# A change to a kernel

A Trainium2 kernel in raw Bass. Each change is traced through the code before it is run; then its result is given, and at the end why.

## The inputs

From the reference program:

~~~python
kernel_name = 'mk_vit_tower_d2_tok_img768_r4_b35e6d'
~~~

The reference program's inputs, by name, type and shape:

~~~text
x: float32 [16, 96, 96, 3]
L0_tok_W_proj: float32 [768, 192]
L0_tok_b_proj: float32 [192]
L0_tok_cls_token: float32 [1, 1, 192]
L0_tok_pos_embedding: float32 [37, 192]
L0_attn_ln1_g: float32 [192]
L0_attn_ln1_b: float32 [192]
L0_attn_Wq: float32 [192, 192]
L0_attn_bq: float32 [192]
L0_attn_Wk: float32 [192, 16]
L0_attn_bk: float32 [16]
L0_attn_Wv: float32 [192, 16]
L0_attn_bv: float32 [16]
L0_attn_ln2_g: float32 [192]
L0_attn_ln2_b: float32 [192]
L0_attn_Wg: float32 [192, 8]
L0_attn_bg: float32 [8]
L0_attn_W1: float32 [8, 192, 768]
L0_attn_b1: float32 [8, 768]
L0_attn_W2: float32 [8, 768, 192]
L0_attn_b2: float32 [8, 192]
L0_ffn_w1: float32 [192, 96]
L0_ffn_b1: float32 [96]
L0_ffn_w2: float32 [96, 8]
L0_ffn_b2: float32 [8]
L0_ffn_down_w: float32 [8, 192, 256]
L0_ffn_down_b: float32 [8, 256]
L0_ffn_up_w: float32 [8, 256, 192]
L0_ffn_gamma: float32 [192]
L0_ffn_beta: float32 [192]
L1_attn_w_qkv: float32 [192, 576]
L1_attn_w_proj: float32 [192, 192]
L1_attn_b_proj: float32 [192]
L1_attn_temperature: float32 [12, 1, 1]
L1_ffn_slots: float32 [64, 192]
L1_ffn_scale: float32 [64]
L1_ffn_fc1_weight: float32 [64, 192, 768]
L1_ffn_fc1_bias: float32 [64, 768]
L1_ffn_fc2_weight: float32 [64, 768, 192]
L1_ffn_fc2_bias: float32 [64, 192]
L1_ffn_norm_weight: float32 [192]
~~~

## The kernel

This version passes the check below. Parts that the changes do not touch are left out, as marked.

~~~python
from contextlib import ExitStack
import numpy as np
import concourse.bass as bass
from concourse import mybir
F32 = mybir.dt.float32
I32 = mybir.dt.int32
ALU = mybir.AluOpType
ACT = mybir.ActivationFunctionType
X = mybir.AxisListType.X
B, IMG, PATCH, CH = 16, 96, 16, 3
D = 192
KH = D // 2
S = (IMG // PATCH) ** 2 + 1
NTOK = B * S
IPT = 3
TR = IPT * S
TT = -(-B // IPT)
NPAD = TR * TT
LAST = NTOK - (TT - 1) * TR
NH = NTOK // 2
HEADS, HD = 12, 16
HH = HEADS // 2
HW = HH * S
NE = 8
FF = 768
FT = FF // 128
DZ = 256
ZT = DZ // 128
SLOTS = 64
# ... lines 30 to 36 left out
LN_EPS = 1e-5
RT = 128
NRT = (NTOK + NE * (RT - 1)) // RT
LEVELS = -(-NTOK // RT)
CONSTS = {}
# ... lines 42 to 49 left out
def constant_table():
    c = np.zeros((128, NCONST), np.float32)
    def put(name, a):
        lo, hi = CONSTS[name]
# ... lines 54 to 62 left out
    cos, sin = np.cos(ang), np.sin(ang)
# ... lines 64 to 78 left out
def bcast(ap, axis, n):
    ap = ap.unsqueeze(axis)
    shape = list(ap.shape)
    shape[axis] = n
    return ap.broadcast_to(shape)
def vit_tower(nc, w, consts, out):
    with ExitStack() as ctx:
        def sb(name, shape, dtype=F32):
            return ctx.enter_context(nc.sbuf_tensor(name, shape, dtype))
        sems = {}
        def sem(name):
            if name not in sems:
                sems[name] = ctx.enter_context(nc.semaphore(name))
            return sems[name]
        ps = ctx.enter_context(nc.psum_tensor("ps", [128, 8, 512], F32))
# ... lines 94 to 99 left out
        def carve(which, parts, n):
            lo = at[which]
            at[which] = lo + n
            assert at[which] <= QP * 3 * FF
            return (wa, wb)[which][0:parts, lo:lo + n]
# ... lines 105 to 107 left out
        downr = carve(0, KH, 2 * 2 * DZ).rearrange("p (u k f) -> p u k f", u=2, k=2)
        upr = carve(0, 128, 2 * ZT * D).rearrange("p (u j d) -> p u j d", u=2, j=ZT)
# ... lines 110 to 117 left out
        ob = carve(1, 128, 2 * D).rearrange("p (u d) -> p u d", u=2)
        at[1] = 0
        hT = carve(1, 128, (ZT + 1) * NPAD).rearrange("p (m n) -> p m n", m=ZT + 1)
        ohT = carve(1, 128, NPAD)
        xs = carve(1, RT, 2 * D).rearrange("p (u d) -> p u d", u=2)
        xk = carve(1, KH + 1, 2 * 2 * RT).rearrange("p (u k n) -> p u k n", u=2, k=2)
        hs = carve(1, RT, 2 * FF).rearrange("p (u f) -> p u f", u=2)
# ... lines 125 to 130 stand in the diff
        ntile = carve(1, TR, 3 * NE).rearrange("p (n e) -> p n e", n=3)
        below = carve(1, TR, NE * NE).rearrange("p (a b) -> p a b", a=NE)
        owner = carve(1, 1, NRT * NE).rearrange("p (t e) -> p t e", t=NRT)
# ... lines 134 to 140 stand in the diff
            lo, hi = CONSTS[name]
            return cst[0:parts, lo:hi]
        ident = const("ident")
        h = sb("h", [TR, TT, D])
# ... lines 145 to 151 stand in the diff
        nw = sb("nw", [TR, D])
        st = sb("st", [TR, TT, 6])
        mv = sb("mv", [TR, TT, 2])
        rs = sb("rs", [TR, 8])
        ve = sb("ve", [TR, 8])
        rs2 = sb("rs2", [TR, 8])
        rs3 = sb("rs3", [TR, 8])
        m6 = sb("m6", [TR, 4, TT])
        sst = sb("sst", [SLOTS, 12])
        place = sb("place", [TR, TT], I32)
        tile_expert = sb("tile_expert", [1, NRT], I32)
        xsorted = nc.dram_tensor("xsorted", (NRT * RT, D), F32).ap()
# ... lines 164 to 176 stand in the diff
                v = v.rearrange(f"p ({' '.join(names)}) -> p {' '.join(names)}", **dict(zip(names, dims)))
            return v
        posr = share(TR, D)
        addr = share(TR, D)
# ... lines 181 to 188 stand in the diff
        b2pad = share(128, D)
        w1s = share(KH, 2, KH)
# ... lines 191 to 193 left out
        downb = share(128, 2, ZT)
        gamma = share(TR, D)
        beta = share(TR, D)
        wqkv1 = share(KH, 2, 3 * D)
        wpr1 = share(KH, 2, D)
# ... lines 199 to 206 stand in the diff
        den = share(128, 2, HEADS)
        lg = share(TR, TT, NE)
# ... lines 209 to 212 left out
        used[0] = 0
# ... lines 214 to 217 left out
        hid = share(128, FF)
# ... lines 219 to 222 left out
        mxd = share(SLOTS, 2, B)
        mxc = share(TR, 2, TT)
        disp = cmT[0:SLOTS, :]
        def load(eng, dst, src, name):
            eng.dma_start(dst, src).then_inc(sem(name), 16)
# ... lines 228 to 238 left out
        N_TOK, N_ATT0, N_SMALL = 10, 6, 23
# ... lines 240 to 242 left out
        def w2_load(sp, u, e):
# ... lines 244 to 252 stand in the diff
        def fc2_load(sp, u, q, g):
            for s in (2 * q, 2 * q + 1):
                load(sp, fc2[:, u, s * FT * D:(s + 1) * FT * D], fc2d[g, s], f"ld_fc2_{u}_{q}")
# ... lines 256 to 275 left out
        def emb_out(m, n):
            return xT[:, m, 0:NTOK].rearrange("p (b s) -> p b s", s=S)[:, :, 1:S]\
# ... lines 278 to 280 left out
        def hid_out(k, par):
# ... lines 282 to 290 stand in the diff
        @block.sync
        def _(sp):
# ... lines 293 to 324 left out
            ):
                load(sp, dst, src, "ld_small")
# ... lines 327 to 330 left out
            for u in range(2):
# ... lines 332 to 338 stand in the diff
                fc1_load(sp, 0, q, 0)
# ... lines 340 to 363 left out
                load(sp, ysorted[(NRT - 2 + u) * RT:(NRT - 1 + u) * RT], ys[:, u], f"st_sorted_{u}")
# ... lines 365 to 372 stand in the diff
            replicate_v(sp)
            gather_heads(sp)
            for u in range(2):
                sp.wait_ge(sem(f"gather{u}"), 16 * PAIRS)
            for q in range(QP):
                fc2_load(sp, 1, q, 1)
            with sp.Fori(0, NG // 2 - 1) as g2:
# ... lines 380 to 391 left out
            rows = out.rearrange("b s d -> (b s) d")
# ... lines 393 to 405 left out
        def _(pe):
            idn = ident
            def mm(o, l, r, start=True, stop=True, **k):
                return pe.matmul(o, l, r, start=start, stop=stop, **k)
            def to_features(name, src):
                for j in range(TT // 2):
                    for i in range(2):
                        tt = 2 * j + i
                        pe.wait_ge(sem("rows"), TT * NORM[name] + tt + 1)
                        for c in range(2):
                            ins = pe.transpose(ps[0:KH, j, 256 * c + TR * i:256 * c + TR * i + TR],
                                               src[:, tt, KH * c:KH * c + KH], idn[0:TR, 0:TR])
                    ins.then_inc(sem("tp"), 1)
            def attention():
                def scores(j):
                    pe.wait_ge(sem("kblk"), j + 1)
                    if j >= 3:
                        pe.wait_ge(sem("s_read"), j - 2)
                    for c in range(2):
                        for i in range(2):
                            b = 2 * j + i
# ... lines 427 to 437 stand in the diff
                    for g in range(4):
# ... lines 439 to 444 stand in the diff
                        pe.wait_ge(sem("o_ready"), j - 1)
                    for g in range(4):
                        for i in range(2):
                            n = (64, S)[i]
                            ins = mm(ps[64 * i:64 * i + n, 5 + j % 2, 51 * g:51 * g + 51],
# ... lines 450 to 455 stand in the diff
                for v in range(2):
# ... lines 457 to 467 left out
                if k >= 1:
                    embed(pe, mm, k - 1)
            embed(pe, mm, KT - 1)
            pe.wait_ge(sem("emb_cols"), 4)
            for j in range(TT // 2):
                for i in range(2):
                    for c in range(2):
# ... lines 475 to 495 stand in the diff
                for k in range(2):
                    ins = mm(ps[0:TR, 6, NE * tt:NE * tt + NE], xT[:, k, TR * tt:TR * tt + TR], wg0[:, k, :],
# ... lines 498 to 501 left out
            mm(ps[0:TR, 5, 0:(TT + 1) * NE], before, oh[:].rearrange("p t e -> p (t e)"), True, False,
# ... lines 503 to 520 left out
            def tile_pair(p, last):
                for u in range(2):
# ... lines 523 to 525 left out
                    for n in range(2):
                        for k in range(2):
                            rows = KH + 1 - k
# ... lines 529 to 555 left out
            to_features("ffn", a)
            pe.wait_ge(sem("cols"), 3 * TURN["ffn"] + 3)
            for n in range(2):
                for k in range(2):
                    ins = mm(ps[0:KH, 6 + n, 0:NH], w1s[:, k, :], xT[:, k, NH * n:NH * n + NH], k == 0, k == 1)
            ins.then_inc(sem("router_mm"), 1)
            pe.wait_ge(sem("router_h"), 2)
# ... lines 563 to 580 stand in the diff
                        if tt >= 2:
                            pe.wait_ge(sem("ffn_y"), e * TT + tt)
# ... lines 583 to 591 stand in the diff
                for k in range(2):
                    ins = mm(ps[0:TR, 4 + tt // 2, D * (tt % 2):D * (tt % 2) + D], xT[:, k, TR * tt:TR * tt + TR],
# ... lines 594 to 608 left out
            for u in range(2):
                pe.wait_ge(sem(f"gather{u}"), 16 * PAIRS)
# ... lines 611 to 616 left out
            pe.wait_ge(sem("cols"), 3 * TURN["proj"] + 3)
            for tt in range(TT):
                for k in range(2):
                    ins = mm(ps[0:TR, 5 + tt // 2, D * (tt % 2):D * (tt % 2) + D], xT[:, k, TR * tt:TR * tt + TR],
# ... lines 621 to 623 left out
            to_features("tok", t)
            pe.wait_ge(sem("cols"), 3 * TURN["tok"] + 3)
# ... lines 626 to 637 stand in the diff
                ins = pe.transpose(ps[0:TR, 6, SLOTS * tt:SLOTS * tt + SLOTS], disp[:, TR * tt:TR * tt + TR],
                                   idn[0:SLOTS, 0:SLOTS])
# ... lines 640 to 655 left out
            with pe.Fori(0, NG // 2) as g2:
                for u in range(2):
# ... lines 658 to 662 left out
                    for q in range(QP):
                        pe.wait_ge(sem(f"ld_fc1_{u}_{q}"), g2 * 16 + 16)
# ... lines 665 to 676 left out
                    pe.wait_ge(sem("hid"), g * 2 + 2)
# ... lines 678 to 684 left out
                    for q in range(QP):
                        pe.wait_ge(sem(f"ld_fc2_{u}_{q}"), g2 * 32 + 32)
# ... lines 687 to 704 left out
                self.eng.wait_ge(self.sem, self.n)
# ... lines 706 to 720 stand in the diff
                                      ALU.subtract, ALU.mult).then_inc(sem("rows"), 1)
                dve.wait_ge(sem("rows"), TT * NORM[name] + TT)
            def attention():
                def before(j):
                    dve.wait_ge(sem("s_mm"), j + 1)
                    v = ps[:, j % 3, 0:HEADS * S].rearrange("p (h n) -> p h n", h=HEADS)
                    o = sc[:, j % 3, :].rearrange("p (h n) -> p h n", h=HEADS)
# ... lines 728 to 732 left out
                    dve.tensor_tensor(o, o, bcast(mx[:, j % 2, :], 2, S), ALU.subtract).then_inc(sem("s_sub"), 1)
                def after(j):
                    dve.wait_ge(sem("o_mm"), j + 1)
                    v = ps[0:101, 5 + j % 2, 0:204].rearrange("p (h d) -> p h d", h=HEADS)
                    step(dve.reciprocal(den[0:101, j % 2, :], v[:, :, HD:HD + 1].rearrange("p h o -> p (h o)")))
                    if j >= 2:
                        dve.wait_ge(sem(f"gather{j % 2}"), 32 * (j // 2))
                    dve.tensor_tensor(ob[0:101, j % 2, :].rearrange("p (h d) -> p h d", h=HEADS), v[:, :, 0:HD],
# ... lines 741 to 750 stand in the diff
            def first_max(src, mask):
                step(dve.tensor_reduce(m6[:, 0, :], src[:], X, ALU.max))
                step(dve.tensor_tensor(mask, src[:], bcast(m6[:, 0, :], 2, NE), ALU.is_equal))
                step(dve.tensor_tensor(key[:], mask, bcast(const("rev", TR), 1, TT), ALU.mult))
                step(dve.tensor_reduce(m6[:, 0, :], key[:], X, ALU.max))
                step(dve.tensor_tensor(mask, key[:], bcast(m6[:, 0, :], 2, NE), ALU.is_equal))
# ... lines 757 to 772 left out
            for j in range(TT // 2):
                dve.wait_ge(sem("emb_tp"), j + 1)
                ins = dve.tensor_tensor(h[:, 2 * j:2 * j + 2, :],
# ... lines 776 to 781 stand in the diff
            step(dve.tensor_tensor(sst[:, 8:9], sst[:, 6:7], sst[:, 6:7], ALU.mult))
# ... lines 783 to 799 stand in the diff
                    dve.wait_ge(sem("ld_att0"), 16 * N_ATT0)
                dve.tensor_tensor(qkv[:, 2 * j:2 * j + 2, :],
                                  ps[0:TR, 3 + j, 0:448].rearrange("p (i d) -> p i d", i=2),
                                  bcast(bqkv0[:], 1, 2), ALU.add).then_inc(sem("qkv0"), 1)
# ... lines 804 to 823 stand in the diff
            dve.wait_ge(sem("s0_exp"), 1)
            step(dve.tensor_scalar(s0[:, 1], s0[:, 0], float(HEADS), None, ALU.mult))
            step(dve.reciprocal(s0[:, 1], s0[:, 1]))
            step(dve.scalar_tensor_tensor(out=s0[:, 0], in0=s0[:, 0], scalar=float(HEADS), in1=s0[:, 1],
                                          op0=ALU.mult, op1=ALU.mult))
# ... lines 829 to 834 stand in the diff
            first_max(lg, oh1)
            dve.tensor_scalar(oh[:, TT - 1, :], oh[:, TT - 1, :], const("valid", TR), None, ALU.mult)\
# ... lines 837 to 839 left out
            step(dve.tensor_tensor(count, bcast(total, 2, LEVELS), bcast(const("level", TR), 1, NE), ALU.is_gt))
            step(dve.tensor_reduce(ntile[:, 0, :], count, X, ALU.add))
# ... lines 842 to 858 left out
            dve.tensor_copy(ohT[0:NE, 4 * TR:NPAD], ps[0:NE, 3, 0:2 * TR]).then_inc(sem("ohT"), 1)
# ... lines 860 to 873 left out
            def experts(name, gates):
                with dve.Fori(0, NE // 2) as e2:
                    for u in range(2):
# ... lines 877 to 881 left out
                        for tt in range(TT):
                            dve.wait_ge(sem(f"{name}_y_mm"), e * TT + (tt + 1))
                            dve.scalar_tensor_tensor(out=a[:, tt, :], in0=ps[0:TR, 4 + tt % 2, 0:D],
                                                     scalar=gcol[:, u, tt:tt + 1], in1=a[:, tt, :],
# ... lines 886 to 894 stand in the diff
            step(dve.tensor_reduce(m6[:, 0, :], lg[:], X, ALU.max))
            dve.tensor_tensor(lg[:], lg[:], bcast(m6[:, 0, :], 2, NE), ALU.subtract).then_inc(sem("router_sub"), 1)
            dve.wait_ge(sem("router_exp"), 1)
            step(dve.tensor_reduce(m6[:, 0, :], lg[:], X, ALU.add))
            step(dve.reciprocal(m6[:, 1, :], m6[:, 0, :]))
            step(dve.tensor_tensor(lg[:], lg[:], bcast(m6[:, 1, :], 2, NE), ALU.mult))
# ... lines 901 to 912 left out
            dve.tensor_tensor(gate[:], oh1, bcast(m6[:, 1, :], 2, NE), ALU.mult).then_inc(sem("ffn_y"), 1)
            step(dve.tensor_tensor(h[:], h[:], bcast(beta[:], 1, TT), ALU.add))
            experts("ffn", gate)
            stats(a).then_inc(sem("var"), 1)
            dve.wait_ge(sem("var"), VARIANCE["u"] + 1)
# ... lines 918 to 921 left out
            dve.wait_ge(sem("rstd"), ROOT["u"] + 1)
# ... lines 923 to 933 left out
            for j in range(TT // 2):
                dve.wait_ge(sem("proj_mm"), j + 1)
                ins = dve.tensor_tensor(h[:, 2 * j:2 * j + 2, :], h[:, 2 * j:2 * j + 2, :],
                                        ps[0:TR, 5 + j, 0:2 * D].rearrange("p (i d) -> p i d", i=2), ALU.add)
            step(ins)
            stats(h).then_inc(sem("var"), 1)
            dve.wait_ge(sem("var"), VARIANCE["tok0"] + 1)
            for tt in range(TT):
                dve.scalar_tensor_tensor(out=a[:, tt, :], in0=h[:, tt, :], scalar=mv[:, tt, 0:1], in1=nw[:],
# ... lines 943 to 948 stand in the diff
            dve.wait_ge(sem("rows"), TT * NORM["tok"] + TT)
            dve.wait_ge(sem("squares"), TT)
# ... lines 951 to 965 stand in the diff
            cps = ps[0:TR, 3, 0:TT * SLOTS].rearrange("p (t s) -> p t s", t=TT)
            step(dve.tensor_reduce(mxc[:, 0, :], cps, X, ALU.max))
            dve.tensor_tensor(comb[:], cps, bcast(mxc[:, 0, :], 2, SLOTS), ALU.subtract).then_inc(sem("comb_sub"), 1)
            dve.wait_ge(sem("disp_exp"), 1)
            dd = by_image(disp[:, 0:NTOK])
            step(dve.tensor_reduce(mxd[:, 0, :], dd, X, ALU.add))
            step(dve.reciprocal(mxd[:, 1, :], mxd[:, 0, :]))
            dve.tensor_tensor(dd, dd, bcast(mxd[:, 1, :], 2, S), ALU.mult).then_inc(sem("disp"), 1)
# ... lines 974 to 976 left out
            dve.tensor_tensor(comb[:], comb[:], bcast(mxc[:, 1, :], 2, SLOTS), ALU.mult).then_inc(sem("comb"), 1)
            dve.wait_ge(sem("disp_tp"), 1)
            dve.tensor_tensor(dmt[:], bcast(ps[0:TR, 6, 0:TT * SLOTS].rearrange("p (t s) -> p t s", t=TT), 2, IPT),
                              bcast(bcast(const("vmask", TR), 1, TT), 3, SLOTS), ALU.mult).then_inc(sem("dm"), 1)
# ... lines 981 to 998 left out
        def _(act):
            def columns(name, affine=None):
                for j in range(TT // 2):
                    act.wait_ge(sem("tp"), 3 * TURN[name] + j + 1)
                    lo, hi = 2 * TR * j, 2 * TR * j + 2 * TR
                    if affine is None:
                        act.activation(xT[:, :, lo:hi], ps[0:KH, j, :].rearrange("p (c n) -> p c n", c=2)[:, :, 0:2 * TR],
                                       ACT.Copy).then_inc(sem("cols"), 1)
# ... lines 1007 to 1010 left out
                    ins.then_inc(sem("cols"), 1)
            def attention():
                def values(j):
                    if j >= 2:
                        act.wait_ge(sem("o_mm"), j - 1)
                    for x in range(IPT):
                        ins = act.activation(
                            vblk[:, j % 2, :, 17 * x:17 * x + HD],
                            vrep[:, 2 * j:2 * j + 2, :].rearrange("p i (g n) -> p (i g) n", g=4)[:, :, HD * x:HD * x + HD],
                            ACT.Identity, scale=const("vmask", TR)[:, x:x + 1])
                    ins.then_inc(sem("vblk"), 1)
                def exps(j):
                    act.wait_ge(sem("s_sub"), j + 1)
                    act.activation(sc[:, j % 3, :], sc[:, j % 3, :], ACT.Exp, scale=HD ** -0.5).then_inc(sem("exp"), 1)
                act.wait_ge(sem("v_ones"), 1)
                act.wait_ge(sem("vrep"), 16 * 9)
                values(0)
# ... lines 1028 to 1041 stand in the diff
                    act.wait_ge(sem("patches_tp"), 2 * (k - 4) + 2)
                act.activation(rows_of(k), xin[:, 2 * k:2 * k + 2].rearrange("p r v c -> p v r c"), ACT.Copy)\
                    .then_inc(sem("patches_rows1"), 1)
                for kk in (k - 1, k):
                    act.wait_ge(sem("patches_tp"), 2 * kk + 2)
                    act.activation(patT[:, kk, 288:576], ps[0:KH, (2 * kk + 1) % 4, 0:288], ACT.Copy)\
# ... lines 1048 to 1050 left out
            for n in range(2):
                act.activation(emb_out(1, n), emb_in(1, n), ACT.Copy).then_inc(sem("emb_cols"), 1)
# ... lines 1053 to 1055 left out
            act.activation(s0[:, 0], s0[:, 0], ACT.Exp, scale=HD ** -0.5).then_inc(sem("s0_exp"), 1)
# ... lines 1057 to 1084 left out
            for n in range(2):
                act.activation(rT[:, NH * n:NH * n + NH], ps[0:KH, 6 + n, 0:NH], ACT.Gelu, bias=b1s[:, 0:1])\
# ... lines 1087 to 1089 left out
            with act.Fori(0, NE // 2) as e2:
                for u in range(2):
                    e = e2 * 2 + u
# ... lines 1093 to 1099 stand in the diff
                act.wait_ge(sem("qk1_mm"), q + 1)
                dst = (qT, kT)[q // 4]
                act.activation(dst[:, q // 2 % 2, NH * (q % 2):NH * (q % 2) + NH], ps[0:KH, q % 4, 0:NH], ACT.Copy)\
# ... lines 1103 to 1105 left out
            for tt in range(TT):
                act.wait_ge(sem("centred"), tt + 1)
# ... lines 1108 to 1113 stand in the diff
            act.activation(comb[:], comb[:], ACT.Exp).then_inc(sem("comb_exp"), 1)
            for c in range(3):
                act.wait_ge(sem("y_mm"), c + 1)
                act.activation(ycmp[64:128, c], ps[64:128, c, :].rearrange("p (b j) -> p j b", b=B), ACT.Copy)\
                    .then_inc(sem("y_copied"), 1)
            with act.Fori(0, NG) as g:
                act.wait_ge(sem("fc1_used"), g + 2)
                for n in range(2):
                    act.activation(hid[:, 384 * n:384 * n + 384], ps[:, n, 0:384], ACT.Gelu).then_inc(sem("hid"), 1)
                act.wait_ge(sem("cm_tp"), g + 2)
                act.activation(cmT[:, 3 * TR:NPAD], ps[:, 4, 0:3 * TR], ACT.Copy).then_inc(sem("cmT"), 1)
                act.wait_ge(sem("hidT_tp"), g * 2 + 2)
                for par in range(2):
                    act.activation(hid_out(1, par), hid_in(1, par), ACT.Copy).then_inc(sem("hidT"), 1)
        @block.gpsimd
        def _(pool):
# ... lines 1130 to 1135 stand in the diff
                if floor:
                    step(ins)
                    ins = pool.tensor_scalar(out_, out_, 1e5, None, ALU.min)
                ins.then_inc(sem("rstd"), 1)
            def keys():
                for j in range(B // 2):
                    if j >= 2:
                        pool.wait_ge(sem("s_mm"), j - 1)
                    for i in range(2):
                        b = 2 * j + i
                        for c in range(2):
                            ins = pool.tensor_tensor(kblk[:, j % 2, c, i, :].rearrange("p (x n) -> p x n", x=HH),
                                                     bcast(kT[:, c, S * b:S * b + S], 1, HH),
                                                     bcast(const("kmask", KH), 2, S), ALU.mult)
                    ins.then_inc(sem("kblk"), 1)
            plus = (LN_EPS, None, ALU.add)
            pool.memset(xT[:], 0.0)
            pool.memset(b2pad[:], 0.0)
            pool.memset(oh[:, TT, :], 0.0)
# ... lines 1155 to 1175 stand in the diff
            pool.wait_ge(sem("place"), 1)
            for tt in range(TT):
# ... lines 1178 to 1182 left out
            for tt in range(TT):
# ... lines 1184 to 1190 stand in the diff
            pool.tensor_copy(vblk[:].rearrange("p u n (x c) -> p (u n) x c", x=IPT)[:, :, :, HD],
# ... lines 1192 to 1206 stand in the diff
            pool.wait_ge(sem("y_copied"), 6)
            with pool.Fori(0, NG // 2) as g2:
# ... lines 1209 to 1230 left out
def kernel(**inputs):
# ... lines 1232 to 1239 left out
    table = constant_table()
# ... lines 1241 to 1246 left out
~~~

## The check

Each version is built for the chip and then run in the instruction-level simulator with its race detector on. The run must end, and the outputs must be finite and agree with the reference within bounds. A version can fail by a data race, a semaphore race, a deadlock, NaN or inf, wrong values, a read of memory that it has not written, or a refusal by the build. The simulator fills memory that was never written with NaN and refuses most reads of bytes that still belong to an earlier tile. The race detector takes semaphore waits and drains, with what follows from them, as order. Queue order serves between TensorE's matmuls and transposes, except in the row-tile case below; on another engine it does not order a compute instruction's write after an earlier compute instruction's read, whatever the distance. It also counts as data races, when nothing orders them, two engines on one PSUM bank and 32-partition quadrant, reads included; two matmuls from different row tiles of one tiling mode into one bank and quadrant; and two Pool instructions in which different Q7 cores both read or both write the same 16 partitions, the cores being counted from each operand's start partition. A wait on an engine's compute instruction covers its earlier compute instructions. Most reads of SBUF or PSUM bytes last written under another tensor's name are refused, padding included.

## Change 1, to the kernel above

~~~diff
--- before.py
+++ after.py
@@ -125,6 +125,7 @@
         hk = carve(1, 128, 2 * FT * RT).rearrange("p (u m n) -> p u m n", u=2, m=FT)
         ys = carve(1, RT, 2 * D).rearrange("p (u d) -> p u d", u=2)
         zeros = carve(1, RT, NRT // 2 * D)
+        krot, ktmp, kq = (carve(1, TR, TT * HD).rearrange("p (t d) -> p t d", t=TT) for _ in range(3))
         order = carve(1, TR, 2 * TR)
         before, ones = order[:, 0:TR], order[:, TR:2 * TR]
         count = carve(1, TR, NE * LEVELS).rearrange("p (e l) -> p e l", e=NE)
@@ -134,7 +135,7 @@
         owned = carve(1, 1, NRT)
         prow = carve(1, TR, TT * NE).rearrange("p (t e) -> p t e", t=TT)
         psum_row = carve(1, TR, TT)
-        zT = hT[:, 0:ZT, :]
+        zT = (hT[:, 0:ZT, :], hs.rearrange("p u f -> p (u f)")[:, 0:ZT * NPAD].rearrange("p (m n) -> p m n", m=ZT))
         rT = hT[0:KH, ZT, :]
         cst = sb("cst", [128, NKEEP])
         def const(name, parts=128):
@@ -145,7 +146,7 @@
         a = sb("a", [TR, TT, D])
         t = sb("t", [TR, TT, D])
         xT = sb("xT", [KH, 2, NPAD])
-        slT = sb("slT", [KH, 2, SLOTS])
+        slT = sb("slT", [KH, 2, 2 * SLOTS])
         slots = sb("slots", [SLOTS, D])
         slsc = sb("slsc", [SLOTS, 1])
         lnv = sb("lnv", [KH, 4, 2])
@@ -164,13 +165,13 @@
         ysorted = nc.dram_tensor("ysorted", (NRT * RT, D), F32).ap()
         fb1 = sb("fb1", [128, 2, FF])
         fb2 = sb("fb2", [128, 2, D])
-        shared = sb("shared", [128, 8416])
+        shared = sb("shared", [128, 8288])
         used = [0]
         def share(parts, *dims):
             n = int(np.prod(dims))
             lo = used[0]
             used[0] += n
-            assert used[0] <= 8416, used[0]
+            assert used[0] <= 8288, used[0]
             v = shared[0:parts, lo:lo + n]
             names = "abcd"[:len(dims)]
             if len(dims) > 1:
@@ -181,8 +182,6 @@
         wqkv0 = share(KH, 2, D + 2 * HD)
         bqkv0 = share(TR, D + 2 * HD)
         qkv = share(TR, TT, D + 2 * HD)
-        krot = share(TR, TT, HD)
-        ktmp = share(TR, TT, HD)
         s0 = share(TR, 2, TT, HEADS)
         wg0 = share(KH, 2, NE)
         bg0 = share(TR, NE)
@@ -199,8 +198,6 @@
         bpr1 = share(TR, D)
         temp = share(128, HEADS)
         dmask = share(128, HEADS, S)
-        rtmp = share(TR, TT, D)
-        used[0] -= TT * D
         sc = share(128, 3, HEADS * S)
         pT = share(TR, 2, 512)
         mx = share(128, 2, HEADS)
@@ -244,9 +241,10 @@
             load(sp, w2r[:, u], w2d[bass.ds(e, 1)].rearrange("o p m d -> p (o m) d"), f"ld_w2_{u}")
         def expert_of(sp, tile):
             return sp.value_load(tile_expert[0:1, bass.ds(tile, 1)], min_val=0, max_val=NE - 1)
-        def ffn_load(sp, u, e):
+        def down_load(sp, u, e):
             load(sp, downr[:, u], downd[e], f"ld_down_{u}")
             load(sp, downb[:, u], downbd[e], f"ld_down_{u}")
+        def up_load(sp, u, e):
             load(sp, upr[:, u], upd[e], f"ld_up_{u}")
         def fc1_load(sp, u, q, g):
             load(sp, fc1[:, u, q * 3 * FF:(q + 1) * 3 * FF], fc1d[g, q], f"ld_fc1_{u}_{q}")
@@ -282,9 +280,10 @@
             return hidT[:, 3 * k:3 * k + 3, par, :].rearrange("p m (q two b) -> p m q two b", q=QP, two=2)[:, :, :, par, :]
         def hid_in(k, par):
             return ps[:, 3 + k, 0:384].rearrange("p (m q two b) -> p m q two b", m=3, q=QP, two=2)[:, :, :, par, :]
-        NORM = {n: i for i, n in enumerate(("in0", "ln1", "ln2", "ffn", "ln3", "tok"))}
-        ROOT = {n: i for i, n in enumerate(("slots", "in0", "ln1", "ln2", "ffn", "u", "ln3", "tok0", "tok"))}
-        VARIANCE = {n: i for i, n in enumerate(("slots", "in0", "ln2", "ffn", "u", "ln3", "tok0"))}
+        NORM = {n: i for i, n in enumerate(("ln1", "ln2", "ffn", "ln3", "tok"))}
+        ROOT = {n: i for i, n in enumerate(("ln1", "in0", "slots", "ln2", "ffn", "u", "ln3", "tok0", "tok"))}
+        VARIANCE = {n: i for i, n in enumerate(("in0", "slots", "ln2", "ffn", "u", "ln3", "tok0"))}
+        VARIANCE["ln1"] = VARIANCE["in0"]
         TURN = {n: i for i, n in enumerate(("ln1", "ln2", "ffn", "ln3", "proj", "tok"))}
         PAIRS = B // 2
         block = ctx.enter_context(nc.Block())
@@ -332,7 +331,8 @@
                 load(sp, xsorted[u * NRT // 2 * RT:(u + 1) * NRT // 2 * RT].rearrange("(k p) d -> p k d", p=RT),
                      zeros.rearrange("p (k d) -> p k d", d=D), f"st_sorted_{u}")
             for u in range(2):
-                ffn_load(sp, u, u)
+                down_load(sp, u, u)
+                up_load(sp, u, u)
             for u in range(2):
                 bias_load(sp, u, u)
             for q in range(QP):
@@ -365,8 +365,10 @@
             with sp.Fori(0, NE // 2 - 1) as e2:
                 for u in range(2):
                     e = e2 * 2 + u
-                    sp.wait_ge(sem("ffn_y_mm"), TT * e + TT)
-                    ffn_load(sp, u, e + 2)
+                    sp.wait_ge(sem("ffn_z"), e * 4 + 4)
+                    down_load(sp, u, e + 2)
+                    sp.wait_ge(sem("ffn_y_mm"), e * TT + TT)
+                    up_load(sp, u, e + 2)
             sp.wait_ge(sem("ffn_y_mm"), TT * NE)
             for q in range(QP):
                 fc1_load(sp, 1, q, 1)
@@ -427,11 +429,7 @@
                             ins = mm(ps[64 * i:64 * i + 64, j % 3, HW * c:HW * c + HW],
                                      qT[:, c, S * b:S * b + 64], kblk[:, j % 2, c, i, :])
                     ins.then_inc(sem("s_mm"), 1)
-                scores(0)
-                scores(1)
-                for j in range(PAIRS):
-                    if j + 2 < PAIRS:
-                        scores(j + 2)
+                def transposes(j):
                     pe.wait_ge(sem("exp"), j + 1)
                     if j >= 2:
                         pe.wait_ge(sem("pT"), j - 1)
@@ -439,6 +437,7 @@
                         ins = pe.transpose(ps[0:TR, 3 + j % 2, 128 * g:128 * g + 128],
                                            sc[:, j % 3, TR * g:TR * g + TR], idn)
                     ins.then_inc(sem("pT_mm"), 1)
+                def outputs(j):
                     pe.wait_ge(sem("pT"), j + 1)
                     pe.wait_ge(sem("vblk"), j + 1)
                     if j >= 2:
@@ -450,6 +449,15 @@
                                      pT[:, j % 2, 128 * g + 64 * i:128 * g + 64 * i + n],
                                      vblk[:, j % 2, 4 * i + g, :])
                     ins.then_inc(sem("o_mm"), 1)
+                scores(0)
+                scores(1)
+                for j in range(PAIRS + 1):
+                    if j + 2 < PAIRS:
+                        scores(j + 2)
+                    if j < PAIRS:
+                        transposes(j)
+                    if j >= 1:
+                        outputs(j - 1)
             pe.wait_ge(sem("ld_cst"), 16)
             pe.wait_ge(sem("ld_wproj"), 16)
             for k in range(KT):
@@ -475,21 +483,21 @@
                         ins = pe.transpose(ps[0:TR, j, D * i + KH * c:D * i + KH * c + KH],
                                            xT[:, c, TR * (2 * j + i):TR * (2 * j + i) + TR], idn[0:KH, 0:KH])
                 ins.then_inc(sem("emb_tp"), 1)
+            to_features("ln1", t)
+            pe.wait_ge(sem("cols"), 3 * TURN["ln1"] + 3)
+            pe.wait_ge(sem("ld_att0"), 16 * N_ATT0)
+            W3 = D + 2 * HD
+            for tt in range(TT):
+                for k in range(2):
+                    ins = mm(ps[0:TR, 3 + tt // 2, W3 * (tt % 2):W3 * (tt % 2) + W3],
+                             xT[:, k, TR * tt:TR * tt + TR], wqkv0[:, k, :], k == 0, k == 1)
+                if tt % 2:
+                    ins.then_inc(sem("qkv0_mm"), 1)
             pe.wait_ge(sem("slots_rows"), 1)
             for c in range(2):
                 ins = pe.transpose(ps[0:KH, 7, SLOTS * c:SLOTS * c + SLOTS], slots[:, KH * c:KH * c + KH],
                                    idn[0:SLOTS, 0:SLOTS])
             ins.then_inc(sem("slots_tp"), 1)
-            to_features("ln1", t)
-            pe.wait_ge(sem("cols"), 3 * TURN["ln1"] + 3)
-            pe.wait_ge(sem("ld_att0"), 16 * N_ATT0)
-            W3 = D + 2 * HD
-            for tt in range(TT):
-                for k in range(2):
-                    ins = mm(ps[0:TR, 3 + tt // 2, W3 * (tt % 2):W3 * (tt % 2) + W3],
-                             xT[:, k, TR * tt:TR * tt + TR], wqkv0[:, k, :], k == 0, k == 1)
-                if tt % 2:
-                    ins.then_inc(sem("qkv0_mm"), 1)
             to_features("ln2", t)
             pe.wait_ge(sem("cols"), 3 * TURN["ln2"] + 3)
             for tt in range(TT):
@@ -563,18 +571,21 @@
             for tt in range(TT):
                 ins = mm(ps[0:TR, 6, NE * tt:NE * tt + NE], rT[:, TR * tt:TR * tt + TR], w2s[:])
             ins.then_inc(sem("logits_mm"), 1)
-            pe.wait_ge(sem("ffn_y"), 1)
-            with pe.Fori(0, NE // 2) as e2:
+            def hidden(u, e2, after):
+                pe.wait_ge(sem(f"ld_down_{u}"), e2 * 32 + 32)
+                if after is not None:
+                    pe.wait_ge(sem("ffn_z"), after)
+                for j in range(ZT):
+                    for n in range(2):
+                        for k in range(2):
+                            ins = mm(ps[:, 2 * j + n, 0:NH], downr[:, u, k, j:DZ:ZT], xT[:, k, NH * n:NH * n + NH],
+                                     k == 0, k == 1)
+                        ins.then_inc(sem("ffn_z_mm"), 1)
+            def expert_pair(e2, last):
                 for u in range(2):
                     e = e2 * 2 + u
-                    pe.wait_ge(sem(f"ld_down_{u}"), e2 * 32 + 32)
-                    for j in range(ZT):
-                        for n in range(2):
-                            q = 2 * j + n
-                            for k in range(2):
-                                ins = mm(ps[:, q, 0:NH], downr[:, u, k, j:DZ:ZT], xT[:, k, NH * n:NH * n + NH],
-                                         k == 0, k == 1)
-                            ins.then_inc(sem("ffn_z_mm"), 1)
+                    if not (last and u):
+                        hidden(1 - u, e2 + u, e * 4 + 4)
                     pe.wait_ge(sem("ffn_z"), e * 4 + 4)
                     pe.wait_ge(sem(f"ld_up_{u}"), e2 * 16 + 16)
                     for tt in range(TT):
@@ -583,9 +594,13 @@
                         else:
                             pe.wait_ge(sem("ffn_y"), e * TT + 1)
                         for j in range(ZT):
-                            ins = mm(ps[0:TR, 4 + tt % 2, 0:D], zT[:, j, TR * tt:TR * tt + TR], upr[:, u, j, :],
+                            ins = mm(ps[0:TR, 4 + tt % 2, 0:D], zT[u][:, j, TR * tt:TR * tt + TR], upr[:, u, j, :],
                                      j == 0, j == ZT - 1)
                         ins.then_inc(sem("ffn_y_mm"), 1)
+            hidden(0, 0, None)
+            with pe.Fori(0, NE // 2 - 1) as e2:
+                expert_pair(e2, False)
+            expert_pair(NE // 2 - 1, True)
             to_features("ln3", t)
             pe.wait_ge(sem("cols"), 3 * TURN["ln3"] + 3)
             for tt in range(TT):
@@ -626,12 +641,12 @@
             pe.wait_ge(sem("slT"), 1)
             for n in range(2):
                 for k in range(2):
-                    ins = mm(ps[0:SLOTS, 4 + n, 0:NH], slT[:, k, :], xT[:, k, NH * n:NH * n + NH], k == 0, k == 1)
-            ins.then_inc(sem("disp_mm"), 1)
-            for tt in range(TT):
-                for k in range(2):
-                    ins = mm(ps[0:TR, 3, SLOTS * tt:SLOTS * tt + SLOTS], xT[:, k, TR * tt:TR * tt + TR],
-                             slT[:, k, :], k == 0, k == 1)
+                    ins = mm(ps[:, 4 + n, 0:NH], slT[:, k, :], xT[:, k, NH * n:NH * n + NH], k == 0, k == 1)
+                ins.then_inc(sem("disp_mm"), 1)
+            pe.wait_ge(sem("logits"), 2)
+            for tt in range(TT):
+                ins = pe.transpose(ps[0:TR, 3, SLOTS * tt:SLOTS * tt + SLOTS], hid[0:SLOTS, TR * tt:TR * tt + TR],
+                                   idn[0:SLOTS, 0:SLOTS])
             ins.then_inc(sem("comb_mm"), 1)
             pe.wait_ge(sem("disp"), 1)
             for tt in range(TT):
@@ -706,15 +721,16 @@
         @block.vector
         def _(dve):
             step = Steps(dve, "dve_step")
-            def stats(src):
-                for tt in range(TT):
-                    ins = dve.bn_stats(st[:, tt, :], src[:, tt, :])
-                step(ins)
+            def stats(src, done=False):
+                if not done:
+                    for tt in range(TT):
+                        ins = dve.bn_stats(st[:, tt, :], src[:, tt, :])
+                    step(ins)
                 for tt in range(TT):
                     ins = dve.bn_aggr(mv[:, tt, :], st[:, tt, :])
                 return ins
-            def normalise(name, src, dst):
-                stats(src).then_inc(sem("var"), 1)
+            def normalise(name, src, dst, done=False):
+                stats(src, done).then_inc(sem("var"), 1)
                 dve.wait_ge(sem("rstd"), ROOT[name] + 1)
                 for tt in range(TT):
                     dve.tensor_scalar(dst[:, tt, :], src[:, tt, :], mv[:, tt, 0:1], rs[:, tt:tt + 1],
@@ -741,10 +757,11 @@
                                       bcast(den[0:101, j % 2, :], 2, HD), ALU.mult).then_inc(sem("o_ready"), 1)
                 before(0)
                 before(1)
-                for j in range(PAIRS):
+                for j in range(PAIRS + 1):
                     if j + 2 < PAIRS:
                         before(j + 2)
-                    after(j)
+                    if j >= 1:
+                        after(j - 1)
                 for u in range(2):
                     dve.wait_ge(sem(f"gather{u}"), 16 * PAIRS)
             oh1 = oh[:, 0:TT, :]
@@ -776,6 +793,16 @@
                                         ps[0:TR, j, 0:2 * D].rearrange("p (i d) -> p i d", i=2),
                                         bcast(posr[:], 1, 2), ALU.add)
             step(ins)
+            stats(h).then_inc(sem("var"), 1)
+            dve.wait_ge(sem("var"), VARIANCE["in0"] + 1)
+            dve.wait_ge(sem("rstd"), ROOT["ln1"] + 1)
+            for tt in range(TT):
+                dve.tensor_scalar(t[:, tt, :], h[:, tt, :], mv[:, tt, 0:1], rs2[:, tt:tt + 1],
+                                  ALU.subtract, ALU.mult).then_inc(sem("rows"), 1)
+            dve.wait_ge(sem("rstd"), ROOT["in0"] + 1)
+            for tt in range(TT):
+                dve.tensor_scalar(a[:, tt, :], h[:, tt, :], mv[:, tt, 0:1], rs[:, tt:tt + 1],
+                                  ALU.subtract, ALU.mult)
             dve.wait_ge(sem("ld_small"), 16 * N_SMALL)
             step(dve.bn_stats(sst[:, 0:6], slots[:]))
             step(dve.bn_aggr(sst[:, 6:8], sst[:, 0:6]))
@@ -783,17 +810,6 @@
             dve.tensor_tensor(sst[:, 9:10], sst[:, 8:9], sst[:, 7:8], ALU.add).then_inc(sem("var"), 1)
             step(dve.tensor_tensor(dmask[:], bcast(const("eye"), 1, HEADS), bcast(temp[:], 2, S), ALU.mult))
             step(dve.tensor_scalar(dmask[:], dmask[:], -1.0, 1.0, ALU.mult, ALU.add))
-            dve.wait_ge(sem("rstd"), ROOT["slots"] + 1)
-            dve.tensor_scalar(slots[:], slots[:], sst[:, 10:11], slsc[:, 0:1], ALU.mult, ALU.mult)\
-                .then_inc(sem("slots_rows"), 1)
-            dve.wait_ge(sem("slots_tp"), 1)
-            dve.tensor_copy(slT[:], ps[0:KH, 7, 0:2 * SLOTS].rearrange("p (c n) -> p c n", c=2))\
-                .then_inc(sem("slT"), 1)
-            normalise("in0", h, a)
-            dve.wait_ge(sem("rstd"), ROOT["ln1"] + 1)
-            for tt in range(TT):
-                dve.tensor_scalar(t[:, tt, :], h[:, tt, :], mv[:, tt, 0:1], rs2[:, tt:tt + 1],
-                                  ALU.subtract, ALU.mult).then_inc(sem("rows"), 1)
             for j in range(TT // 2):
                 dve.wait_ge(sem("qkv0_mm"), j + 1)
                 if j == 0:
@@ -804,20 +820,20 @@
             dve.wait_ge(sem("qkv0"), TT // 2)
             def heads(ap, n):
                 return ap.rearrange("p t (h e) -> p t h e", h=n)
-            def rope(src, dst, tmp, n):
-                def table(name, lo, hi):
-                    return bcast(bcast(const(name, TR)[:, lo:hi], 1, n), 1, TT)
-                half = HD // 2
-                dve.tensor_tensor(heads(dst, n), heads(src, n), table("cos", 0, HD), ALU.mult)
-                dve.tensor_tensor(heads(tmp, n)[:, :, :, 0:half], heads(src, n)[:, :, :, half:HD],
-                                  table("sin", 0, half), ALU.mult)
-                step(dve.tensor_tensor(heads(tmp, n)[:, :, :, half:HD], heads(src, n)[:, :, :, 0:half],
-                                       table("sin", half, HD), ALU.mult))
-                return dve.tensor_tensor(dst, dst, tmp, ALU.add)
-            step(rope(qkv[:, :, 0:D], t[:], rtmp, HEADS))
-            step(rope(qkv[:, :, D:D + HD], krot[:], ktmp[:], 1))
+            half = HD // 2
+            def table(name, lo, hi):
+                return bcast(const(name, TR)[:, lo:hi], 1, TT)
+            k0 = qkv[:, :, D:D + HD]
+            dve.tensor_tensor(krot, k0, table("cos", 0, HD), ALU.mult)
+            dve.tensor_tensor(ktmp[:, :, 0:half], k0[:, :, half:HD], table("sin", 0, half), ALU.mult)
+            step(dve.tensor_tensor(ktmp[:, :, half:HD], k0[:, :, 0:half], table("sin", half, HD), ALU.mult))
+            step(dve.tensor_tensor(krot, krot, ktmp, ALU.add))
+            dve.tensor_tensor(kq, krot, table("cos", 0, HD), ALU.mult)
+            step(dve.tensor_tensor(ktmp, krot, table("sin", 0, HD), ALU.mult))
+            dve.tensor_tensor(kq[:, :, 0:half], kq[:, :, 0:half], ktmp[:, :, half:HD], ALU.add)
+            step(dve.tensor_tensor(kq[:, :, half:HD], kq[:, :, half:HD], ktmp[:, :, 0:half], ALU.add))
             q4 = heads(t[:], HEADS)
-            step(dve.tensor_tensor(q4, q4, bcast(krot[:], 2, HEADS), ALU.mult))
+            step(dve.tensor_tensor(q4, heads(qkv[:, :, 0:D], HEADS), bcast(kq, 2, HEADS), ALU.mult))
             step(dve.tensor_reduce(s0[:, 0], q4, X, ALU.add))
             step(dve.tensor_tensor(s0[:, 1], s0[:, 0], s0[:, 0], ALU.max))
             dve.tensor_tensor(s0[:, 0], s0[:, 0], s0[:, 1], ALU.subtract).then_inc(sem("s0_sub"), 1)
@@ -829,6 +845,14 @@
             step(dve.tensor_tensor(q4, bcast(s0[:, 0], 3, HD), bcast(qkv[:, :, D + HD:D + 2 * HD], 2, HEADS), ALU.mult))
             step(dve.tensor_tensor(a[:], a[:], t[:], ALU.add))
             normalise("ln2", a, t)
+            dve.wait_ge(sem("rstd"), ROOT["slots"] + 1)
+            dve.tensor_scalar(slots[:], slots[:], sst[:, 10:11], slsc[:, 0:1], ALU.mult, ALU.mult)\
+                .then_inc(sem("slots_rows"), 1)
+            dve.wait_ge(sem("slots_tp"), 1)
+            for i in range(2):
+                ins = dve.tensor_copy(slT[:, :, SLOTS * i:SLOTS * i + SLOTS],
+                                      ps[0:KH, 7, 0:2 * SLOTS].rearrange("p (c n) -> p c n", c=2))
+            ins.then_inc(sem("slT"), 1)
             dve.wait_ge(sem("gate_mm"), 1)
             step(dve.tensor_tensor(lg[:], ps[0:TR, 6, 0:TT * NE].rearrange("p (t e) -> p t e", t=TT),
                                    bcast(bg0[:], 1, TT), ALU.add))
@@ -886,9 +910,15 @@
                                                      op0=ALU.mult, op1=ALU.add).then_inc(sem(f"{name}_y"), 1)
                 dve.wait_ge(sem(f"{name}_y"), NE * TT + 1)
             step(dve.tensor_tensor(h[:], h[:], a[:], ALU.add))
-            dve.wait_ge(sem("gathered"), 16 * TT)
-            step(dve.tensor_tensor(h[:], h[:], t[:], ALU.add))
-            normalise("ffn", h, a)
+            for tt in range(TT):
+                dve.wait_ge(sem(f"gathered{tt}"), 16)
+                dve.tensor_tensor(h[:, tt, :], h[:, tt, :], t[:, tt, :], ALU.add).then_inc(sem("gather_sum"), 1)
+                if tt:
+                    dve.wait_ge(sem("gather_sum"), tt)
+                    dve.bn_stats(st[:, tt - 1, :], h[:, tt - 1, :])
+            dve.wait_ge(sem("gather_sum"), TT)
+            step(dve.bn_stats(st[:, TT - 1, :], h[:, TT - 1, :]))
+            normalise("ffn", h, a, True)
             dve.wait_ge(sem("logits_mm"), 1)
             step(dve.tensor_tensor(lg[:], ps[0:TR, 6, 0:TT * NE].rearrange("p (t e) -> p t e", t=TT),
                                    bcast(b2s[:], 1, TT), ALU.add))
@@ -943,6 +973,8 @@
                                          op0=ALU.subtract, op1=ALU.mult).then_inc(sem("centred"), 1)
             dve.wait_ge(sem("centred"), TT)
             dve.wait_ge(sem("rstd"), ROOT["tok"] + 1)
+            step(dve.scalar_tensor_tensor(out=rs3[:, 0:TT], in0=rs2[:, 0:TT], scalar=1e5, in1=m6[:, 3, :],
+                                          op0=ALU.mult, op1=ALU.min))
             for tt in range(TT):
                 dve.tensor_scalar(t[:, tt, :], a[:, tt, :], rs3[:, tt:tt + 1], None, ALU.mult)\
                     .then_inc(sem("rows"), 1)
@@ -951,15 +983,15 @@
             for tt in range(TT):
                 ins = dve.tensor_scalar(a[:, tt, :], a[:, tt, :], rs2[:, tt:tt + 1], None, ALU.mult)
             step(ins)
-            dve.wait_ge(sem("disp_mm"), 1)
             dve.wait_ge(sem("soft_zero"), 1)
             def by_image(ap):
                 return ap.rearrange("p (b s) -> p b s", s=S)
             for n in range(2):
-                ins = dve.tensor_reduce(mxd[:, 0, 8 * n:8 * n + 8], by_image(ps[0:SLOTS, 4 + n, 0:NH]), X, ALU.max)
+                dve.wait_ge(sem("logits"), n + 1)
+                ins = dve.tensor_reduce(mxd[:, 0, 8 * n:8 * n + 8], by_image(hid[0:SLOTS, NH * n:NH * n + NH]), X, ALU.max)
             step(ins)
             for n in range(2):
-                ins = dve.tensor_tensor(by_image(disp[:, NH * n:NH * n + NH]), by_image(ps[0:SLOTS, 4 + n, 0:NH]),
+                ins = dve.tensor_tensor(by_image(disp[:, NH * n:NH * n + NH]), by_image(hid[0:SLOTS, NH * n:NH * n + NH]),
                                         bcast(mxd[:, 0, 8 * n:8 * n + 8], 2, S), ALU.subtract)
             ins.then_inc(sem("disp_sub"), 1)
             dve.wait_ge(sem("comb_mm"), 1)
@@ -1028,14 +1060,14 @@
                 exps(0)
                 exps(1)
                 for j in range(PAIRS):
-                    if j + 1 < PAIRS:
-                        values(j + 1)
                     if j + 2 < PAIRS:
                         exps(j + 2)
                     act.wait_ge(sem("pT_mm"), j + 1)
                     if j >= 2:
                         act.wait_ge(sem("o_mm"), j - 1)
                     act.activation(pT[:, j % 2, :], ps[0:TR, 3 + j % 2, :], ACT.Copy).then_inc(sem("pT"), 1)
+                    if j + 1 < PAIRS:
+                        values(j + 1)
             for k in range(1, KT, 2):
                 act.wait_ge(sem(f"ld_x{k // 2}"), 16)
                 if k >= 4:
@@ -1093,7 +1125,7 @@
                     act.wait_ge(sem(f"ld_down_{u}"), e2 * 32 + 32)
                     for q in range(2 * ZT):
                         act.wait_ge(sem("ffn_z_mm"), e * 4 + (q + 1))
-                        act.activation(zT[:, q // 2, NH * (q % 2):NH * (q % 2) + NH], ps[:, q, 0:NH], ACT.Gelu,
+                        act.activation(zT[u][:, q // 2, NH * (q % 2):NH * (q % 2) + NH], ps[:, q, 0:NH], ACT.Gelu,
                                        bias=downb[:, u, q // 2:q // 2 + 1]).then_inc(sem("ffn_z"), 1)
             columns("ln3")
             for q in range(8):
@@ -1108,6 +1140,11 @@
                 act.activation(t[:, tt, :], a[:, tt, :], ACT.Square, accum_out=m6[:, 2, tt:tt + 1])\
                     .then_inc(sem("squares"), 1)
             columns("tok")
+            act.wait_ge(sem("soft_zero"), 1)
+            for n in range(2):
+                act.wait_ge(sem("disp_mm"), n + 1)
+                act.activation(hid[0:SLOTS, NH * n:NH * n + NH], ps[0:SLOTS, 4 + n, 0:NH], ACT.Copy)\
+                    .then_inc(sem("logits"), 1)
             act.wait_ge(sem("disp_sub"), 1)
             act.activation(disp[:, 0:NTOK], disp[:, 0:NTOK], ACT.Exp).then_inc(sem("disp_exp"), 1)
             act.wait_ge(sem("comb_sub"), 1)
@@ -1130,6 +1167,8 @@
             step = Steps(pool, "pool_step")
             def root(out_, in_, eps, name, rows=TR, n=TT, floor=False):
                 pool.wait_ge(sem("var"), VARIANCE[name] + 1)
+                if ROOT[name]:
+                    pool.wait_ge(sem("rstd"), ROOT[name])
                 half = const("mhalf", rows)[:, 0:n]
                 step(pool.tensor_scalar(ve[0:rows, 0:n], in_, *eps))
                 ins = pool.tensor_tensor(out_, ve[0:rows, 0:n], half, ALU.pow)
@@ -1155,21 +1194,15 @@
             pool.memset(fb1[:], 0.0)
             pool.memset(fb2[:], 0.0).then_inc(sem("pads_zero"), 1)
             pool.wait_ge(sem("ld_cst"), 16)
-            root(sst[:, 10:11], sst[:, 9:10], (float(D), None, ALU.mult), "slots", SLOTS, 1, True)
+            twice = (1.0 + LN_EPS, LN_EPS * LN_EPS, ALU.mult, ALU.add)
+            root(rs2[:, 0:TT], mv[:, :, 1], twice, "ln1")
             root(rs[:, 0:TT], mv[:, :, 1], plus, "in0")
-            def second_root(name):
-                step(pool.tensor_tensor(ve[:, 0:TT], rs[:, 0:TT], rs[:, 0:TT], ALU.mult))
-                step(pool.tensor_tensor(ve[:, 0:TT], ve[:, 0:TT], mv[:, :, 1], ALU.mult))
-                step(pool.tensor_scalar(ve[:, 0:TT], ve[:, 0:TT], *plus))
-                step(pool.tensor_tensor(ve[:, 0:TT], ve[:, 0:TT], const("mhalf", TR)[:, 0:TT], ALU.pow))
-                return pool.tensor_tensor(rs2[:, 0:TT], rs[:, 0:TT], ve[:, 0:TT], ALU.mult)
-            pool.wait_ge(sem("rstd"), ROOT["in0"] + 1)
-            second_root("ln1").then_inc(sem("rstd"), 1)
             pool.wait_ge(sem("emb_cols"), 4)
             pool.memset(zeros, 0.0).then_inc(sem("zeros"), 1)
             pool.memset(xk[:], 1.0).then_inc(sem("xk_ones"), 1)
             pool.memset(ohT[:], 0.0)
             pool.memset(hT[:, :, NTOK:NPAD], 0.0).then_inc(sem("h_pads"), 1)
+            root(sst[:, 10:11], sst[:, 9:10], (float(D), None, ALU.mult), "slots", SLOTS, 1, True)
             root(rs[:, 0:TT], mv[:, :, 1], plus, "ln2")
             for u in range(2):
                 pool.wait_ge(sem(f"st_sorted_{u}"), 16)
@@ -1184,7 +1217,7 @@
                 n = TR if tt < TT - 1 else LAST
                 pool.indirect_dma_start(t[0:n, tt, :], None, ysorted,
                                         bass.IndirectOffsetOnAxis(ap=place[0:n, tt:tt + 1], axis=0))\
-                    .then_inc(sem("gathered"), 16)
+                    .then_inc(sem(f"gathered{tt}"), 16)
             for name in ("ffn", "u", "ln3"):
                 root(rs[:, 0:TT], mv[:, :, 1], plus, name)
             pool.memset(qT[:, :, NTOK:NPAD], 0.0).then_inc(sem("q_pads"), 1)
@@ -1192,15 +1225,11 @@
                              bcast(const("vmask", TR), 1, 16)).then_inc(sem("v_ones"), 1)
             pool.wait_ge(sem("qk1"), 8)
             keys()
-            root(rs[:, 0:TT], mv[:, :, 1], plus, "tok0")
-            pool.wait_ge(sem("rstd"), ROOT["tok0"] + 1)
-            step(second_root("tok0"))
+            root(rs2[:, 0:TT], mv[:, :, 1], twice, "tok0")
             pool.wait_ge(sem("squares"), TT)
-            step(pool.tensor_tensor(ve[:, 0:TT], rs2[:, 0:TT], rs2[:, 0:TT], ALU.mult))
-            step(pool.tensor_tensor(ve[:, 0:TT], ve[:, 0:TT], m6[:, 2, :], ALU.mult))
-            step(pool.tensor_tensor(ve[:, 0:TT], ve[:, 0:TT], const("mhalf", TR)[:, 0:TT], ALU.pow))
-            step(pool.tensor_scalar(ve[:, 0:TT], ve[:, 0:TT], 1e5, None, ALU.min))
-            pool.tensor_tensor(rs3[:, 0:TT], rs2[:, 0:TT], ve[:, 0:TT], ALU.mult).then_inc(sem("rstd"), 1)
+            pool.tensor_tensor(m6[:, 3, :], m6[:, 2, :], const("mhalf", TR)[:, 0:TT], ALU.pow)\
+                .then_inc(sem("rstd"), 1)
+            pool.memset(hid[0:SLOTS, NTOK:NPAD], 0.0)
             pool.memset(cmT[:], 0.0)
             pool.memset(hidT[:], 0.0).then_inc(sem("soft_zero"), 1)
             pool.wait_ge(sem("comb"), 1)
~~~

### Trace

1. Inventory, in diff order.
   - `krot` and `ktmp` move into `wb` after `zeros`, and `kq` is added there. `zT` becomes a pair, its second member on `hs`. `slT` doubles. `shared` shrinks to 8288.
   - The loads split into `down_load` and `up_load`. NORM, ROOT and VARIANCE are reordered, and SP waits on `ffn_z`.
   - PE attention is pipelined by one pair. Slot transposes move after qkv0. The ffn hidden matmuls run one expert ahead. Logits are copied to `hid` and transposed.
   - DVE: `stats(done)`, the `after` shift, one variance for two norms, the rope moved onto k, `gathered{tt}`, and `rs3` on DVE.
   - ACT: `values` is later, and a `logits` copy is added. Pool: root order, `twice`, and `m6[:, 3]`.

2. Space. `slT` grows by 128 columns and `shared` loses 128, so the SBUF total is unchanged. The `(q two b)` view of 128 columns with b=16 gives QP=4, so the `wb` limit is 9216. Printed carves: 1998+666+384+512+1536+1536+384+1152+288+222+40+24+64+96+12+48+6 = 8968. One carve line is left out; 248 columns remain for it. The first share phase loses 192 columns and the limit drops 128; the later phase's sum is not fully printed.

3. Does the algebra hold? With r = (v+e)^-0.5, the second root times r is (v(1+e)+e²)^-0.5, which is `twice`. The old `rs3` was rs2·min((rs2²·ss)^-0.5, 1e5) = min(ss^-0.5, 1e5·rs2), the new form. Moving rope to k: the coefficient of q_i is krot_i·cos_i plus krot·sin at the swapped index. `kq` adds `ktmp[half:]` to its first half and `ktmp[0:half]` to its second. These match.

4. Semaphore numbers. `rstd` counts ln1 1, in0 2, slots 3, ln2 4, ffn 5, u 6, ln3 7, tok0 8, tok 9. Pool issues in that order, and each `root` call after the first waits for `ROOT[name]`, which also closes the reuse of `ve`. `var` counts in0 1, slots 2, ln2 3, in DVE order. in0 no longer increments `rows`, and NORM drops it: ln1 waits for 1 to 6, ln2 for 7 to 12.

5. Could moving slots deadlock? DVE passes qkv0 and the ln2 normalise, then raises `slots_rows`. PE waits for that only after issuing qkv0, and before the ln2 transposes. Pool's slots root needs `var` 2, raised before DVE waits on `qkv0_mm`. No cycle. Both `slT` copies precede the increment, and bank 7 is next needed well after DVE answers the gate.

6. Are `krot` and its companions safe in `wb`? DVE writes them after `qkv0_mm`. PE reached that after `emb_cols` 4 and its embedding matmuls, so embedding readers are finished. Pool's memsets and the `zeros` DMA use other columns. Each reuse of `ktmp` has a `step` before it. `t` is overwritten after PE has read it, by `qkv0_mm`.

7. Attention on PE, trip j: scores(j+2), transposes(j), outputs(j-1).
   - `sc`: before(j+2) rewrites the slot that transposes(j-1) read. It waits for `s_mm` j+3, from scores issued after those transposes. At j=1, slot 0 is covered by `s_mm` 4.
   - Banks: scores(3) waits for `s_read` 1. transposes(2) waits for `pT` 1. outputs(2) waits for `o_ready` 1, from after(0).
   - ACT at j=1: `pT` 2, then values(2) waits for `o_mm` 1, issued in PE trip 1 with `pT` 1 and `vblk` 1 already met.
   - Last: trip 8 runs outputs(7) and after(7) only. `o_mm` ends at 8. No cycle.

8. ffn pipeline. PE order is hidden(0), then hidden(1), y(0), hidden(2), y(1), and so on. hidden(1) waits for `ffn_z` 4, so ACT has finished banks 0-3. hidden(2) wants `ld_down_0` 64; SP issues it after `ffn_z` 4. SP then waits for `ffn_y_mm` 6, and y(0) comes before hidden(2) on PE. In the last pair, hidden(1, 3) wants `ld_down_1` 128, and u=1 adds none. Eight hidden passes result.
   Does ACT overwrite `zT[0]` under y(0)? It waits for `ffn_z_mm` 9, from hidden(2), behind y(0); the Trainium skill (TensorE) says matmuls complete in program order. The `downr` and `downb` reload follows `ffn_z` e·4+4, which ACT raises after reading both. The removed `ffn_y` 1 wait is still taken before y(0), which protects banks 4 and 5.

9. Are the pad columns of `zT[1]` ever unwritten? They are flat `hs` columns 592-665 and 1258-1331, inside 2·768. The earlier expert hidden tiles fill that buffer as `[RT, 2, FF]`; the writer's line is left out, but its use as both halves of a tile pair covers both ranges. The values are finite, under the same tensor name, and reach only token rows past 592, where `disp` and the output ignore them.

10. Gather: each indirect DMA has its own semaphore at 16. At tt=1 DVE waits for `gather_sum` 1, then reads h[0]. At the end it waits for 6, and `step` covers all `st` writes. Left-out waits on the old `gathered` name cannot be checked.

11. Logits. PE writes bank 4, raises `disp_mm` 1, then writes bank 5; ACT reads bank 4 and then bank 5, so the banks never meet. Pool clears `hid` columns 592-665 before `soft_zero`; ACT waits for that before copying, and PE waits for `logits` 2, so all 666 columns are written. The `hid` reads precede its Gelu reuse: PE is behind in order, and DVE through `disp_sub`. Bank 3 gets 6·64 = 384 columns, and DVE reads them after `comb_mm`.
    `m6[:, 3]` is new: Pool writes it after `squares` 6, and DVE reads it after `rstd` 9, which also covers `rs2`. An infinity from a zero sum is cut by the min, as the old pow before its min was.

12. Weighing: no printed order fails. Residual risk is the unprinted share total and unprinted users of renamed semaphores. The riskiest new access is ACT writing `zT[0]` for expert 2 while y(0) reads it; `act.wait_ge(sem("ffn_z_mm"), e * 4 + (q + 1))` closes it, since that increment comes from matmuls issued after y(0). The forecast is a pass.

Verdict before the run: it passes the check (chance of passing: 83 in 100).

### Result

The version passed the check.

## Why change 1 passed

A near version failed with a data race:

~~~text
PsumBankConflict: PSUM bank conflict (core 0): Activation READ(ps) and the earlier DVE READ(ps) both use PSUM bank 4, partitions 0-31, and nothing orders them: the earlier instruction is DVE instruction #363 and engine Activation is only synchronized with DVE instructions through #356.
Prior Instruction I-2274 : DVE TensorReduce wait:S[disp_mm]>=1 out=[dt.float32@shared_set+7770:[[8288, 64], [1, 8]]] in=[dt.float32@ps_set+2048:[[4096, 64], [37, 8], [1, 37]]] op=AluOpType.max axis=AxisListType.X 
[cut]
~~~

From that version to this one:

~~~diff
--- before.py
+++ after.py
@@ -988,9 +988,9 @@
                 return ap.rearrange("p (b s) -> p b s", s=S)
             for n in range(2):
-                dve.wait_ge(sem("disp_mm"), n + 1)
-                ins = dve.tensor_reduce(mxd[:, 0, 8 * n:8 * n + 8], by_image(ps[0:SLOTS, 4 + n, 0:NH]), X, ALU.max)
+                dve.wait_ge(sem("logits"), n + 1)
+                ins = dve.tensor_reduce(mxd[:, 0, 8 * n:8 * n + 8], by_image(hid[0:SLOTS, NH * n:NH * n + NH]), X, ALU.max)
             step(ins)
             for n in range(2):
-                ins = dve.tensor_tensor(by_image(disp[:, NH * n:NH * n + NH]), by_image(ps[0:SLOTS, 4 + n, 0:NH]),
+                ins = dve.tensor_tensor(by_image(disp[:, NH * n:NH * n + NH]), by_image(hid[0:SLOTS, NH * n:NH * n + NH]),
                                         bcast(mxd[:, 0, 8 * n:8 * n + 8], 2, S), ALU.subtract)
             ins.then_inc(sem("disp_sub"), 1)
~~~

The place most easily broken is the logits in PSUM banks 4 and 5. The change adds an ACT copy there: after `act.wait_ge(sem("disp_mm"), n + 1)` it reads `ps[0:SLOTS, 4 + n, 0:NH]` into `hid`. In the near version DVE's `tensor_reduce` read the same bank after the same `disp_mm` wait, and its later subtract read it too, so no wait stood between the two readers. The message names the DVE TensorReduce at `ps_set+2048`, which is 4 × 512 words, so bank 4, over 64 partitions. ACT was ordered with DVE only through #356 and the reduce is #363. The ACT side is likely that copy, since the message is cut.

The rule comes from the check's text and the message: two engines on one bank and quadrant race when nothing orders them, reads included. The Trainium skill's PSUM page agrees: read with read raises `PSUM_COLLISION` and can return wrong data.

In this version DVE waits for `sem("logits")` at `n + 1` and reads `hid[0:SLOTS, NH * n:NH * n + NH]` in SBUF, in both the reduce and the subtract. ACT is then the only reader of the logits in banks 4 and 5, and PE writes bank 5 while ACT may read only bank 4. The `logits` count also orders DVE behind ACT's write of `hid`. `soft_zero` orders Pool's clearing of columns 592 to 665 before DVE, ACT and, through `logits`, PE.

The trace in hindsight. The forecast was right. Step 11 came nearest: it follows PE's writes against ACT's reads, bank 4 then bank 5, and notes that `hid` is written behind `soft_zero`. It does not set ACT against DVE, the pair that raced in the near version, nor quote the `logits` wait in DVE; step 12 put the greatest risk on `zT[0]`. Two details are false. Step 2 says that one carve line of `wb` is left out, but by the line numbers every carve after `at[1] = 0` is printed, so 8968 is the whole sum and 248 columns stay free. Step 8 says that ACT reads both `downr` and `downb`: PE reads `downr`, and `ffn_z` covers that read because ACT first waits for `ffn_z_mm`. Neither changes the forecast. Recounted: 8968 columns, `rstd` 9, `ffn_z_mm` 9, `ld_down_1` 128 and 384 columns in bank 3 all hold. Step 2 rests on an inferred QP, step 9 on the unprinted writer of `hs`, and step 10 leaves other `gathered` waits open. The pass settles those for the simulator, along with the share total; it settles nothing about the chip.

To carry over. When a change adds a second engine that copies a PSUM bank to SBUF, check that each old reader of that bank and quadrant on another engine was moved to the copy and waits for the copy's semaphore, or is otherwise ordered against the copy, because two reads of one bank and quadrant also conflict when nothing orders them.
